# A change to a kernel

A Trainium2 kernel in raw Bass. Each change is traced through the code before it is run; then its result is given, and at the end why.

## The inputs

From the reference program:

~~~python
kernel_name = 'mk_conv_seq_d1_conv_nchw512_ab5a8a'
~~~

The reference program's inputs, by name, type and shape:

~~~text
x: float32 [8, 512, 52, 52]
L0_conv_w_off1: float32 [3, 512, 1, 1]
L0_conv_b_off1: float32 [3]
L0_conv_w1: float32 [256, 512, 1, 1]
L0_conv_b1: float32 [256]
L0_conv_g1: float32 [256]
L0_conv_bb1: float32 [256]
L0_conv_m1: float32 [256]
L0_conv_v1: float32 [256]
L0_conv_w_off2: float32 [27, 256, 3, 3]
L0_conv_b_off2: float32 [27]
L0_conv_w2: float32 [512, 256, 3, 3]
L0_conv_b2: float32 [512]
L0_conv_g2: float32 [512]
L0_conv_bb2: float32 [512]
L0_conv_m2: float32 [512]
L0_conv_v2: float32 [512]
~~~

## The kernel

This version passes the check below. Parts that the changes do not touch are left out, as marked.

~~~python
from contextlib import ExitStack
import numpy as np
import concourse.bass as bass
from concourse import mybir
N_IMAGES, C_OUT, HEIGHT, WIDTH = 8, 512, 52, 52
C_MID = C_OUT // 2
IMAGE = HEIGHT * WIDTH
P = 128
PIXELS = N_IMAGES * IMAGE
TILES = PIXELS // P
CHUNK = 13
CHUNKS = TILES // CHUNK
CHUNK_PX = CHUNK * P
TAPS = 9
PLAN = 5 * TAPS
GROUP_TILES = 4
BLOCK_PX = GROUP_TILES * P
SUPER_TILES = (GROUP_TILES,) * (TILES // GROUP_TILES - 1) + (3, 2)
FIRST_TILE = tuple(sum(SUPER_TILES[:s]) for s in range(len(SUPER_TILES)))
# ... lines 20 to 24 left out
VALS = 3
NEARS = 2
TABLE_ROWS = PIXELS + WIDTH
EPS, SLOPE = 1e-5, 0.1
ROUND = 1.5 * 2.0**23
HALVES = ((0, 6), (6, 7))
# ... lines 31 to 34 left out
TURNS = ((0, 3), (3, 4), (7, 3), (10, 3))
DY = 32
SLOTS = 8
FIRST_ROWS = IMAGE + WIDTH
FIRST_CHUNKS = 4
WHOLE_CHUNKS = 3
# ... lines 41 to 49 stand in the diff
    y, x, first = g % IMAGE // WIDTH, g % WIDTH, g // IMAGE * IMAGE + WIDTH
    where = np.zeros((TILES + 1, P, 3), np.float32)
    where[0, :, 2] = WIDTH
    where[1:] = np.stack([y, x, first], -1).reshape(TILES, P, 3)
# ... lines 54 to 58 left out
def pieces(first, count):
    end = (first // IMAGE + 1) * IMAGE
    kt = C_OUT // P
    if first < end < first + count:
        cut = end - first
        return [(first // IMAGE, first % IMAGE, 0, cut, 0, kt), (first // IMAGE + 1, 0, cut, count - cut, 0, kt)]
    return [(first // IMAGE, first % IMAGE, 0, count, k, k + kt // 2) for k in (0, kt // 2)]
def deformable_kernel(nc, x, w1, norm1, w_off2, w2, norm2_col, b_off1, b_off2, where, tap_at,
# ... lines 67 to 71 left out
    table1 = nc.dram_tensor("table1", [TABLE_ROWS, 2 * C_MID], f32, kind="Internal").ap()
    table2 = nc.dram_tensor("table2", [TABLE_ROWS, 2 * C_MID], f32, kind="Internal").ap()
    plan2 = nc.dram_tensor("plan2", [P, TILES + 1, PLAN], f32, kind="Internal").ap()
    KT1 = C_OUT // P
    KT2 = C_MID // P
    N1 = C_MID + 4
    N_OFF = 3 * TAPS
    SLABS = TAPS * KT2
    NORMS = 5
    with ExitStack() as ctx:
        def sb(name, shape, dt=f32):
            return ctx.enter_context(nc.sbuf_tensor(name, shape, dt))
        def sem(name):
            return ctx.enter_context(nc.semaphore(name))
# ... lines 86 to 89 left out
        norm2_cols = sb("norm2_cols", [P, NORMS, KT1])
        bias2 = sb("bias2", [P, KT1])
        ident = sb("ident", [P, P])
# ... lines 93 to 100 left out
        Y_SIZE = CHUNK * C_MID
        G_SIZE = N_OFF
        AT_Y = B_SIZE
# ... lines 104 to 108 left out
        y_stage = h_other = arena[:, AT_Y:AT_Y + Y_SIZE].rearrange("p (t c) -> p t c", t=CHUNK)
# ... lines 110 to 112 left out
        with ExitStack() as first_only:
            w1_hi, w1_lo = (first_only.enter_context(nc.sbuf_tensor(name, [P, KT1, N1], f32r))
                            for name in ("w1_hi", "w1_lo"))
        z_sb = sb("z_sb", [P, KT1, BLOCK_PX])
        SLOT_SIZE = 4 * C_MID
        AT_W1 = AT_A + KT1 * CHUNK_PX
        IN_H_OTHER = [n for n in range(SLOTS, GATHERS)
                      if AT_Y <= n * SLOT_SIZE and (n + 1) * SLOT_SIZE <= AT_A]
        IN_H_STAGE = [n for n in range(SLOTS, GATHERS)
                      if AT_Y <= n * SLOT_SIZE and (n + 1) * SLOT_SIZE <= AT_A + Y_SIZE and n not in IN_H_OTHER]
        IN_H_T = [n for n in range(SLOTS, GATHERS)
                  if AT_Y <= n * SLOT_SIZE and n not in IN_H_OTHER + IN_H_STAGE]
        IN_Q = [n for n in range(SLOTS, GATHERS) if n * SLOT_SIZE < AT_Y]
        PLACE = [(TILES + n) % SLOTS for n in range(SLOTS)] + IN_H_OTHER + IN_H_STAGE + IN_H_T + IN_Q
        assert len(PLACE) == GATHERS and len(set(PLACE)) == GATHERS
        AT_STAGE = AT_C
        stage = arena[:, AT_STAGE:AT_STAGE + 2 * KT1 * BLOCK_PX].rearrange("p (b k n) -> p b k n", b=2, k=KT1)
        VAL_SIZE = GROUP_TILES * C_MID
        val_first = sb("val_first", [P, VAL_SIZE])
        val_second = arena[:, AT_W1:AT_W1 + VAL_SIZE]
        val_third = arena[:, GATHERS * SLOT_SIZE:GATHERS * SLOT_SIZE + VAL_SIZE]
        assert GATHERS * SLOT_SIZE + VAL_SIZE <= AT_W1
        def val(r, i):
            buffer = (val_first, val_second, val_third)[r % VALS]
            return buffer[:, i * C_MID:(i + 1) * C_MID]
        x_sb = area_a[:, 0:KT1 * CHUNK_PX].rearrange("p (k n) -> p k n", k=KT1)
        w1_sb = area_a[:, KT1 * CHUNK_PX:].rearrange("p (k n) -> p k n", k=KT1)
        h_stage = area_a[:, 0:CHUNK * C_MID].rearrange("p (t c) -> p t c", t=CHUNK)
        h_t = area_a[:, CHUNK * C_MID:CHUNK * C_MID + KT2 * CHUNK_PX].rearrange("p (k n) -> p k n", k=KT2)
        HALF_SLABS = SLABS // 2
        w2_raw = area_b[:, 0:HALF_SLABS * C_OUT].rearrange("p (s n) -> p s n", s=HALF_SLABS)
        at = HALF_SLABS * C_OUT
        norm1_sb = area_b[:, at:at + NORMS * C_MID].rearrange("p (v n) -> p v n", v=NORMS)
        gather1 = area_b[:, 0:SLOTS * 4 * C_MID].rearrange("p (s n) -> p s n", s=SLOTS)
        at = SLOTS * 4 * C_MID
        q_sb = area_b[0:3 * DY + 1, at:at + Q_SIZE]
        X_SLOTS = 4
        x_hi, x_lo = (v[:, :, :, :].rearrange("p b k n -> p (b k n)")[:, 0:X_SLOTS * C_OUT]
                      .rearrange("p (s k n) -> p s k n", s=X_SLOTS, k=KT1) for v in (val_hi, val_lo))
        at = 0
# ... lines 153 to 160 left out
        bias1 = part(C_MID)
# ... lines 162 to 187 left out
        table2_written = [[sem(f"table2_written_{half}{b}") for half in "ab"] for b in range(2)]
        plan_written = sem("plan_written")
        plan_loaded = [sem(f"plan_loaded_{b}") for b in range(2)]
        table1_written = [sem("table_written_a"), sem("table_written_b")]
        chain1 = sem("chain1")
        y_copied = sem("y_copied")
        w2_split = sem("w2_split")
        const_ready = sem("const_ready")
        bias_ready = sem("bias_ready")
        BAND_COUNT = CHUNKS * len(BANDS)
        CHAIN = 6
# ... lines 199 to 201 left out
        def sample_plan(dve, link, gate_ready, om_ready, tiles, raw, slot, wts, rows, gate_count):
# ... lines 203 to 209 left out
            first = where_sb[:, ds(slot, tiles), 2:3]
# ... lines 211 to 220 left out
            link(nc.vector.scalar_tensor_tensor(out=two(hat_near), in0=two(spot), scalar=1.0, in1=two(hat_near),
                                                op0=ALU.add, op1=ALU.min))
            link(nc.vector.tensor_scalar(two(hat_far), two(spot), -1.0, 2.0, ALU.mult, ALU.add))
            link(nc.vector.scalar_tensor_tensor(out=two(hat_far), in0=two(hat_far), scalar=0.0, in1=two(spot),
                                                op0=ALU.max, op1=ALU.min))
            dve.wait_ge(gate_ready, gate_count)
            for v, t in enumerate((hat_near, hat_far)):
                nc.vector.tensor_scalar(wts(v), axis(t, 1), 0.0, None, ALU.max)
                nc.vector.scalar_tensor_tensor(out=wts(2 + v), in0=axis(t, 0), scalar=0.0, in1=m,
                                               op0=ALU.max, op1=ALU.mult)
            link(nc.vector.scalar_tensor_tensor(out=axis(spot, 0), in0=axis(corner, 0), scalar=float(WIDTH),
                                                in1=axis(corner, 1), op0=ALU.mult, op1=ALU.add))
            link(nc.vector.tensor_tensor(rows, axis(spot, 0), first, ALU.add))
        def linker(dve, done):
            count = [0]
            def link(ins):
                count[0] += 1
                ins.then_inc(done, 1)
                dve.wait_ge(done, count[0])
# ... lines 240 to 255 stand in the diff
            const_loaded = sem("const_loaded")
            x_loaded = [sem(f"x_loaded_{q}") for q in range(4)]
            raw_loaded = [sem("raw_loaded_a"), sem("raw_loaded_b")]
# ... lines 259 to 261 left out
            root_ready = sem("root_ready")
            var_ready = sem("var_ready")
# ... lines 264 to 269 stand in the diff
            CONSTS = 8
            PLANS = ((0, PLANNED), (PLANNED, TILES - PLANNED))
            X_SLOT = [j % X_SLOTS for j in range(CHUNK - 1)] + [2]
            X_BACK = [next(b for b in range(1, CHUNK) if X_SLOT[(j - b) % CHUNK] == X_SLOT[j])
                      for j in range(CHUNK)]
            MOST_BACK = max(X_BACK)
# ... lines 276 to 282 stand in the diff
                sp.dma_start(norm1_sb, norm1.unsqueeze(0).to_broadcast([P, NORMS, C_MID]))\
                    .then_inc(first_loaded, 16)
                for c in range(CHUNKS):
                    for quarter, (j, n) in enumerate(QUARTERS):
                        if c:
                            sp.wait_ge(x_split, CHUNK * (c - 1) + j + n)
                        for image, px, o, count, k0, k1 in pieces(c * CHUNK_PX + j * P, n * P):
                            sp.dma_start(x_sb[:, k0:k1, j * P + o:j * P + o + count],
                                         x[image].rearrange("(k p) n -> p k n", p=P)[:, k0:k1, px:px + count])\
                                .then_inc(x_loaded[quarter], 16)
                        if c == 0 and quarter == 0:
                            for dst, src in (
                                (norm2_cols[:, :, :], norm2_col),
# ... lines 296 to 298 left out
                                (ident[:, :], identity),
                                (where_sb, where),
                            ):
                                sp.dma_start(dst, src).then_inc(const_loaded, 16)
                            for k in range(KT2):
                                sp.dma_start(woff_sb[:, k, :, :],
                                             w_off2[:, k * P:(k + 1) * P, :].rearrange("x p n -> p x n"))\
# ... lines 306 to 312 stand in the diff
                for table in (table1, table2):
# ... lines 314 to 320 stand in the diff
                    pool.dma_start(w2_raw, w2[part_no * HALF_SLABS * P:(part_no + 1) * HALF_SLABS * P, :]
                                   .rearrange("(s p) n -> p s n", p=P)).then_inc(raw_loaded[part_no], 16)
# ... lines 323 to 334 stand in the diff
                                    start=(k == 0 and a is x_hi and b is w1_hi),
                                    stop=(k == KT1 - 1 and a is x_lo))
                        last.then_inc(x_used, 1)
                pe.wait_ge(y_copied, TILES + 6)
            def on_scalar(act, near):
                def root(norm, nth):
                    act.wait_ge(var_ready, nth)
                    nc.scalar.activation(norm[:, 1, :], norm[:, 1, :], ACT.Sqrt).then_inc(root_ready, 1)
                def upper(c, j):
                    for quarter, (j0, _) in enumerate(QUARTERS):
                        if j == j0:
# ... lines 346 to 349 left out
                def copy_y(c, j, written=True):
                    for half, (j0, n) in enumerate(HALVES):
                        if j == j0:
                            act.wait_ge(table1_written[half], (c + 1) * 32)
                    act.wait_ge(x_used, c * CHUNK + j + 1 + MOST_BACK)
                    nc.scalar.activation(y_stage[:, j, :], y_bank(j)[:, 0:C_MID], ACT.Copy)
                    nc.scalar.activation(offsets1[:, ds(c * CHUNK + j, 1), :],
                                         y_bank(j)[:, C_MID:C_MID + 3].unsqueeze(1), ACT.Copy).then_inc(y_copied, 1)
# ... lines 358 to 370 stand in the diff
                            copy_y(c, j - 2, written=not last)
                        elif not first:
                            copy_y(c - 1, CHUNK - 2 + j)
                        if first and j == 3:
# ... lines 375 to 402 stand in the diff
                def variance(norm):
                    nc.vector.tensor_scalar(norm[:, 1, :], norm[:, 1, :], EPS, None, ALU.add)\
                        .then_inc(var_ready, 1)
                dve.sem_inc(om_ready, 1)
# ... lines 407 to 424 stand in the diff
                        dve.wait_ge(raw_loaded[part_no], 16)
                    hi, lo = w2_hi[:, slab, :], w2_lo[:, slab, :]
                    link(nc.vector.tensor_copy(hi, w2_raw[:, s, :]))
                    nc.vector.tensor_tensor(lo, w2_raw[:, s, :], hi.bitcast(f32), ALU.subtract)\
                        .then_inc(w2_split, 1)
                def lower(c, j):
                    dve.wait_ge(hi_ready, c * CHUNK + j + 1)
                    nc.vector.tensor_tensor(x_lo[:, X_SLOT[j], :, :], x_tile(j),
                                            x_hi[:, X_SLOT[j], :, :].bitcast(f32), ALU.subtract)\
                        .then_inc(x_split, 1)
                def plan(nth):
                    tile0, n = PLANS[nth]
                    dve.wait_ge(y_copied, tile0 + n + 6)
# ... lines 438 to 441 left out
                        dve.wait_ge(chain1, nth * PLAN_STEPS_1 + steps[0])
                    sample_plan(dve, link_in_plan, gate_ready, om_ready, n, offsets1[:, tile0:tile0 + n, :],
# ... lines 444 to 461 stand in the diff
                def constants(part_no):
                    if part_no == 0:
                        for dy in range(3):
                            rows = slice(dy * DY, (dy + 1) * DY)
                            nc.vector.tensor_copy(turner[rows, 0:DY], ident[rows, dy * DY:(dy + 1) * DY])
# ... lines 467 to 476 left out
                        nc.vector.memset(q_sb[3 * DY:3 * DY + 1, :], 1.0).then_inc(const_ready, 1)
                chunk(0, first=True, slabs=range(0, 4))
# ... lines 479 to 488 stand in the diff
            gathered = [sem(f"gathered1_{s}") for s in range(SLOTS)]
            near_scaled = sem("near1_scaled")
# ... lines 491 to 498 left out
            hat_ready = sem("hat_ready")
            DRAIN = 14
# ... lines 501 to 506 stand in the diff
            def pair_tiles(pair):
                c, k = divmod(pair, PAIRS)
# ... lines 509 to 512 left out
            def pair_bank(pair):
                at = 512 * (3 + pair % 2)
                return psum_t[:, at:at + 512].rearrange("p (k n) -> p k n", k=KT2)
            def conv_bank(band):
                at = 512 * (1 + band % 2)
                return psum_t[0:3 * DY, at:at + BAND]
            offs = psum_t[:, 0:512].rearrange("p (t n) -> p t n", n=DY)
            def near_bank(t):
                at = 512 * (6 if t < NEAR_AHEAD else 5 + t % 2)
                return psum_t[:, at:at + 2 * C_MID]
# ... lines 523 to 528 left out
            def band_pieces(band, dy):
                pieces, first = [], 0
                for r in range(BAND_ROWS):
                    row = (band * BAND_ROWS + r) % HEIGHT
                    if (dy, row) in ((0, HEIGHT - 1), (2, 0)):
                        pieces += [(first, r, False), (r, r + 1, True)]
                        first = r + 1
# ... lines 536 to 546 left out
            def on_sync(sp):
                for c in range(CHUNKS):
                    n = plan_tiles(c)
                    sp.wait_ge(chain2, (c + 1) * (CHAIN + 1))
                    sp.wait_ge(hat_ready, c + 1)
                    sp.dma_start(plan2[:, c * CHUNK:c * CHUNK + n, :], plan_sb[:, 0:n, :]).then_inc(plan_written, 16)
                    if c == 1:
                        sp.wait_ge(plan_written, 16)
                        for s in range(2):
                            load_plan(sp, s)
            def on_gpsimd(pool):
# ... lines 558 to 563 left out
                for t in range(TILES):
                    if t == PLANNED:
                        pool.wait_ge(chain1, 2 * PLAN_STEPS_1)
                    if t == 0 or chunks_for(t) > chunks_for(t - 1):
                        for half in range(2):
                            pool.wait_ge(table1_written[half], (chunks_for(t) + 1) * 32)
                    if t >= SLOTS:
                        pool.wait_ge(sampled1, t + 1 - SLOTS)
                    pool.sem_inc(gather_cleared, 1)
                    nc.gpsimd.indirect_dma_start(
                        gather1[:, t % SLOTS, :], None,
                        table1[0:image_end(t) + WIDTH, :], bass.IndirectOffsetOnAxis(ap=index1[:, t:t + 1], axis=0))\
                        .then_inc(gathered[t % SLOTS], 16)
            def on_tensor(pe, begin_transpose):
                def transpose_h(pair):
                    c, j, n = pair_tiles(pair)
                    pe.wait_ge(h_ready, tiles_to(pair))
                    if pair >= 2:
                        pe.wait_ge(h_t_ready, tiles_to(pair - 2))
# ... lines 583 to 589 stand in the diff
                    if nth == 0:
                        pe.wait_ge(h_t_ready, last_tile(band) + 1)
                        if band >= 2:
                            pe.wait_ge(folded, folds_to(band - 2))
                    out_rows = conv_bank(band).rearrange("p (r x) -> p r x", x=WIDTH)
                    to, at, w = max(1 - dx, 0), max(dx - 1, 0), WIDTH - abs(dx - 1)
                    b = band % len(BANDS)
                    for kt in range(KT2):
                        h_rows = h_t[:, kt, b * BAND:(b + 1) * BAND].rearrange("p (r x) -> p r x", x=WIDTH)
                        last = nc.tensor.matmul(out_rows[:, :, to:to + w], woff_sb[:, kt, dx, :],
                                                h_rows[:, :, at:at + w],
                                                start=(nth == 0 and kt == 0), stop=(nth == 2 and kt == KT2 - 1))
                    if nth == 2:
                        last.then_inc(convolved, 1)
                def turn(band):
                    c, b = divmod(band, len(BANDS))
                    first, n = TURNS[b]
# ... lines 607 to 613 left out
                    for i in range(first, first + n):
                        last = nc.tensor.matmul(offs[:, i, 0:N_OFF], q_sb[:, q_cols((i - 1) * P, P)],
                                                turner[:, 0:N_OFF], start=True, stop=True)
                    last.then_inc(turned, 1)
                pe.wait_ge(const_ready, 1)
                for t in range(TILES + DRAIN):
                    if t in PAIR_AT:
                        transpose_h(PAIR_AT[t])
# ... lines 622 to 626 left out
                    if t - PLACED in BAND_AT:
                        turn(BAND_AT[t - PLACED])
                pe.wait_ge(chain2, (CHUNKS - 1) * (CHAIN + 1) + 1)
# ... lines 630 to 637 stand in the diff
                        act.wait_ge(chain1, (1 + t // PLANNED) * PLAN_STEPS_1)
                    act.wait_ge(gathered[t % SLOTS], (t // SLOTS + 1) * 16)
                    if 1 <= t < NEAR_AHEAD:
                        act.wait_ge(lines_ready, t)
                    if t > NEAR_AHEAD:
                        act.wait_ge(lines_ready, t - 1)
                    nc.scalar.activation(near_bank(t), gather1[:, t % SLOTS, 0:2 * C_MID], ACT.Identity,
                                         scale=weights1[:, 0, t:t + 1]).then_inc(near_scaled, 1)
# ... lines 646 to 652 left out
                def fold_band(band, dy):
# ... lines 654 to 657 left out
                    rows = slice(dy * DY, (dy + 1) * DY)
                    for r0, r1, outside in band_pieces(band, dy):
                        n = (r1 - r0) * WIDTH
                        to = q_sb[rows, q_cols(b * BAND + (r0 + 1 - dy) * WIDTH, n)]
                        source = zeros[rows, 0:n] if outside else conv_bank(band)[rows, r0 * WIDTH:r1 * WIDTH]
                        nc.scalar.activation(to, source, ACT.Copy).then_inc(folded, 1)
# ... lines 664 to 675 left out
                def hats(c):
# ... lines 677 to 680 left out
                    nc.scalar.activation(wide(hat_near, n), wide(spot, n), ACT.Abs,
                                         bias=plus_half[:, 0:1]).then_inc(hat_half, 1)
                    nc.scalar.activation(wide(hat_far, n), wide(spot, n), ACT.Abs,
                                         bias=minus_half[:, 0:1]).then_inc(hat_half, 1)
                    for v, hat in enumerate((hat_near, hat_far)):
# ... lines 686 to 688 left out
                        last = nc.scalar.activation(axis(hat, n, 0), axis(hat, n, 0), ACT.Relu,
                                                    scale=-1.0, bias=plus_one[:, 0:1])
                    last.then_inc(hat_ready, 1)
                def run(late_modulation):
                    act.wait_ge(const_ready, 1)
                    for t in range(TILES + DRAIN):
                        if NEAR_AHEAD <= t + 1 < TILES:
                            near(t + 1)
                        if t - 2 in PAIR_AT:
                            copy_h_t(PAIR_AT[t - 2])
                        if t == PLAN_AT - 1:
# ... lines 700 to 704 left out
                        if 1 <= c < CHUNKS:
# ... lines 706 to 709 left out
                            if j == 12:
                                hats(c - 1)
                        for half, (j0, n) in enumerate(HALVES):
# ... lines 713 to 720 stand in the diff
                                act.wait_ge(upper_added, TILES)
                            begin_unit(t - TILES - 1)
                    begin_upper()
                    modulation(CHUNKS - 1)
                    hats(CHUNKS - 1)
                return near, run
            def on_vector(dve, begin_units):
                def add_far(t):
                    dve.wait_ge(near_scaled, t + 1)
                    nc.vector.scalar_tensor_tensor(
                        out=gather1[:, t % SLOTS, 0:2 * C_MID], in0=gather1[:, t % SLOTS, 2 * C_MID:4 * C_MID],
                        scalar=weights1[:, 1, t:t + 1], in1=near_bank(t), op0=ALU.mult, op1=ALU.add)\
# ... lines 733 to 738 stand in the diff
                        if j == HALVES[half][0] and c >= 2:
                            dve.wait_ge(table2_written[c % 2][half], written_to(c % 2, c))
# ... lines 741 to 752 stand in the diff
                        .then_inc(sampled1, 1)
# ... lines 754 to 760 stand in the diff
                    ins.then_inc(chain2, 1)
                    dve.wait_ge(chain2, nth)
                def place(c):
                    n, at = plan_tiles(c), c * (CHAIN + 1)
# ... lines 765 to 770 left out
                    link(nc.vector.tensor_tensor(s.rearrange("p t (a k) -> p t a k", k=TAPS),
                                                 offs[:, 0:n, 0:2 * TAPS].rearrange("p t (a k) -> p t a k", k=TAPS),
                                                 yx, ALU.add), at + 1)
                    link(nc.vector.tensor_scalar(k, s, -0.5, HEIGHT - 1.5, ALU.max, ALU.min), at + 2)
                    link(nc.vector.tensor_scalar(k, k, ROUND, ROUND, ALU.add, ALU.subtract), at + 3)
                    link(nc.vector.tensor_tensor(s, s, k, ALU.subtract), at + 4)
                    link(nc.vector.scalar_tensor_tensor(out=axis(corner, n, 0), in0=axis(corner, n, 0),
                                                        scalar=float(WIDTH), in1=axis(corner, n, 1),
                                                        op0=ALU.mult, op1=ALU.add), at + 5)
# ... lines 780 to 782 left out
                def modulate(c):
                    n = plan_tiles(c)
                    m = gate[:, 0:n * TAPS].rearrange("p (t k) -> p t k", k=TAPS)
                    dve.wait_ge(hat_ready, c + 1)
                    for v, hat in enumerate((hat_near, hat_far)):
# ... lines 788 to 804 stand in the diff
                            place(c - 1)
                        if j == 1 and c >= 2:
                            modulate(c - 2)
                    modulate(CHUNKS - 2)
# ... lines 809 to 815 stand in the diff
            copied = [sem(f"table2_copied_{b}") for b in range(COPY_SEMS)]
            stored = [sem(f"stored_{b}") for b in range(2)]
# ... lines 818 to 829 left out
            def tiles_of(r):
                return SUPER_TILES[r // TAPS] if 0 <= r < ALL_TAPS else GROUP_TILES
            def unit(r, i):
                if r < 0:
                    return GROUP_TILES * r + i
# ... lines 835 to 846 left out
            def landing(r, i):
                at = PLACE[slot(r, i)] * SLOT_SIZE
# ... lines 849 to 859 left out
            def weight(r, i, v):
                at = v * TAPS + r % TAPS
# ... lines 862 to 875 left out
            def image_end(s):
                last = (FIRST_TILE[s] + SUPER_TILES[s]) * P - 1
# ... lines 878 to 885 left out
            def residual_of(s):
                first = FIRST_TILE[s] * P
                count = SUPER_TILES[s] * P
                end = (first // IMAGE + 1) * IMAGE
# ... lines 890 to 893 left out
            def on_sync(sp):
# ... lines 895 to 905 left out
                def wait_copy(n):
                    sp.wait_ge(copied[n % COPY_SEMS], (n // COPY_SEMS + 1) * 16)
# ... lines 908 to 916 left out
                def wait_copies_for(s):
                    end = image_end(s) + WIDTH + 1
# ... lines 919 to 921 left out
                def store(s):
                    count, parts = residual_of(s)
                    for oc in range(KT1):
                        sp.wait_ge(finished, s * KT1 + oc + 1)
# ... lines 926 to 929 left out
                sp.wait_ge(plan_written, CHUNKS * 16)
                sp.wait_ge(chain2, PLACES)
                for b in range(2):
                    for half in range(2):
                        sp.wait_ge(table2_written[b][half], written_to(b, CHUNKS))
                for n in range(2):
                    sp.wait_ge(sampled, GATHERS + n * GROUP_TILES)
                    load_x(n)
                    copy(n)
                for s in range(1, SUPERS):
                    if s + 1 < SUPERS:
                        sp.wait_ge(sampled, FIRST_TILE[s] * TAPS)
# ... lines 942 to 945 left out
                    sp.wait_ge(stored[(s - 1) % 2], stores[(s - 1) % 2])
# ... lines 947 to 949 left out
                sp.wait_ge(stored[(SUPERS - 1) % 2], stores[(SUPERS - 1) % 2])
            def on_gpsimd(pool):
                def step(r):
                    if r % TAPS == 0:
                        pool.wait_ge(plan_loaded[plan_of(r)], (r // ROUND_TAPS + 1) * 16)
                    for i in range(tiles_of(r)):
# ... lines 956 to 958 left out
                        elif u < SLOTS:
                            if u == 0:
                                for b in range(2):
                                    for half in range(2):
                                        pool.wait_ge(table2_written[b][half], written_to(b, FIRST_CHUNKS))
                            pool.wait_ge(sampled1, TILES - SLOTS + u + 1)
                        elif PLACE[u] == IN_H_OTHER[0]:
                            pool.wait_ge(h_transposed, (CHUNKS - 1) * CHUNK)
                            for half in range(2):
                                pool.wait_ge(table2_written[1][half], written_to(1, CHUNKS))
                        elif PLACE[u] == IN_H_STAGE[0]:
                            for half in range(2):
                                pool.wait_ge(table2_written[0][half], written_to(0, CHUNKS))
                            pool.wait_ge(h_transposed, TILES)
# ... lines 973 to 976 left out
                        rows = table2[0:image_end(r // TAPS) + WIDTH, :]
                        pool.sem_inc(gather_cleared, 1)
# ... lines 979 to 985 left out
            def on_scalar(act):
# ... lines 987 to 1003 left out
                def evacuate(it, r, oc):
                    n = tiles_of(r) * P
                    act.wait_ge(multiplied, acc_to(it, r, oc))
                    if exists(it, r - TAPS):
                        act.wait_ge(finished, (super_of(it, r) - 1) * KT1 + oc + 1)
                    nc.scalar.activation(z_sb[:, oc, 0:n], psum_acc[:, oc, 0:n], ACT.Identity,
                                         scale=norm2_cols[:, 0, oc:oc + 1],
                                         bias=bias2[:, oc:oc + 1]).then_inc(evacuated, 1)
# ... lines 1012 to 1029 left out
            def on_vector(dve):
                def add_far(it, r, i):
                    dve.wait_ge(near_scaled, units_to(it, r, i))
                    nc.vector.scalar_tensor_tensor(out=landing(r, i)[:, 0:2 * C_MID],
                                                   in0=landing(r, i)[:, 2 * C_MID:4 * C_MID],
                                                   scalar=weight(r, i, 1), in1=psum_near[:, unit(r, i) % NEARS, :],
                                                   op0=ALU.mult, op1=ALU.add).then_inc(lines_ready, 1)
                def add_line(it, r, i):
                    dve.wait_ge(line_scaled, units_to(it, r, i))
                    v = val(r, i)
                    nc.vector.scalar_tensor_tensor(out=v, in0=landing(r, i)[:, C_MID:2 * C_MID],
                                                   scalar=weight(r, i, 3), in1=v,
                                                   op0=ALU.mult, op1=ALU.add).then_inc(sampled, 1)
# ... lines 1043 to 1048 left out
                def relu(it, r, oc):
                    n = tiles_of(r) * P
                    dve.wait_ge(evacuated, super_of(it, r) * KT1 + oc + 1)
# ... lines 1052 to 1054 left out
                def residual(it, r, oc):
# ... lines 1056 to 1059 left out
                    dve.wait_ge(activated, super_of(it, r) * KT1 + oc + 1)
                    nc.vector.tensor_tensor(stage[:, b, oc, 0:n], z_sb[:, oc, 0:n], stage[:, b, oc, 0:n],
                                            ALU.add).then_inc(finished, 1)
                def begin_units():
# ... lines 1064 to 1085 left out
            def on_tensor(pe):
                def transpose(it, r):
# ... lines 1088 to 1090 left out
                    for i in range(tiles_of(r)):
                        for kt in range(KT2):
                            last = nc.tensor.transpose(psum_val[:, kt, i * P:(i + 1) * P],
                                                       val(r, i)[:, kt * P:(kt + 1) * P], ident[:, :])
                    last.then_inc(transposed, 1)
                def multiply(it, r):
                    n, k = tiles_of(r) * P, r % TAPS
                    pe.wait_ge(lo_ready, taps_to(it, r))
                    for oc in range(KT1):
                        if k == 0 and exists(it, r - 1):
                            pe.wait_ge(evacuated, (super_of(it, r) - 1) * KT1 + oc + 1)
                        for kt in range(KT2):
                            w = k * KT2 + kt
                            for a, b in ((w2_hi, val_hi), (w2_hi, val_lo), (w2_lo, val_hi)):
                                last = nc.tensor.matmul(
# ... lines 1106 to 1108 left out
                        last.then_inc(multiplied, 1)
# ... lines 1110 to 1116 left out
        first_sync, first_gpsimd, first_tensor, first_scalar, first_vector = first_stage()
        second_sync, second_gpsimd, second_tensor, second_scalar, second_vector = second_stage()
# ... lines 1119 to 1121 left out
        def _(sp):
            first_sync(sp)
            second_sync(sp)
            third_sync(sp)
# ... lines 1126 to 1137 left out
        def _(act):
            begin_unit, begin_upper, go_on = third_scalar(act)
            near, second = second_scalar(act, begin_unit, begin_upper)
            late_modulation = first_scalar(act, near)
            second(late_modulation)
            go_on()
# ... lines 1144 to 1151 stand in the diff
def kernel(**inputs):
    import concourse.bacc as bacc
    from concourse.bass_utils import run_bass_kernel_spmd as run
    a = {k.removeprefix("L0_conv_"): np.asarray(v) for k, v in inputs.items()}
    where, tap_at = pixel_constants()
    arrays = {
# ... lines 1158 to 1161 left out
        .reshape(3, C_MID, 3 * DY),
        "w2": a["w2"].transpose(2, 3, 1, 0).reshape(TAPS * C_MID, C_OUT),
# ... lines 1164 to 1179 left out
~~~

## The check

Each version is built for the chip and then run in the instruction-level simulator with its race detector on. The run must end, and the outputs must be finite and agree with the reference within bounds. A version can fail by a data race, a semaphore race, a deadlock, NaN or inf, wrong values, a read of memory that it has not written, or a refusal by the build. The simulator fills memory that was never written with NaN and refuses most reads of bytes that still belong to an earlier tile.

## Change 1, to the kernel above

~~~diff
--- before.py
+++ after.py
@@ -41,9 +41,14 @@
 COPY_ROWS = 512
 COPY_SEMS = 4
 PLANNED = CHUNK * TAPS
-NEAR_AHEAD = 4
-FAR_AHEAD = 3
-PLAN_AT = 6
+EARLY = 8
+EARLY_AT = (CHUNKS - 2) * CHUNK + 3
+NEAR_AHEAD = EARLY + 4
+FAR_AHEAD = EARLY + 3
+PLAN_AT = EARLY + 6
+NEAR_SLOT = {EARLY_AT + 2 * t: t for t in range(EARLY)}
+NEAR_SLOT.update({TILES - 4 + n: EARLY + n for n in range(4)})
+FAR_SLOT = {at + 1: t for at, t in NEAR_SLOT.items() if at + 1 < TILES}
 BEGUN = 2 * GROUP_TILES
 def pixel_constants():
     g = np.arange(PIXELS)
@@ -240,16 +245,19 @@
             return link, count
         def copies_of(c):
             return 2 if c < WHOLE_CHUNKS else 1
+        def stored_runs(c, half):
+            j0, n = HALVES[half]
+            cuts = [j0] + [at for at in (GROUP_TILES, EARLY) if c == 0 and j0 < at < j0 + n] + [j0 + n]
+            return [(a, b - a) for a, b in zip(cuts, cuts[1:])]
         def written_to(b, chunks):
-            return sum(copies_of(c) * 16 for c in range(b, chunks, 2))
+            return sum(copies_of(c) * len(stored_runs(c, 0)) * 16 for c in range(b, chunks, 2))
         def load_plan(sp, s):
             n, t = SUPER_TILES[s], FIRST_TILE[s]
             sp.dma_start(plan_in[:, s % 2, 0:n, :], plan2[:, t + 1:t + 1 + n, :]).then_inc(plan_loaded[s % 2], 16)
-        def table_writes(eng, table, source, c, half, written, copies=2):
-            j, n = HALVES[half]
+        def table_writes(eng, table, source, c, j, n, written, copies=2):
             for row, col in ((WIDTH, 0), (0, C_MID))[:copies]:
                 dst = table[ds(c * CHUNK_PX + row + j * P, n * P), col:col + C_MID]
-                eng.dma_start(dst.rearrange("(t p) c -> p t c", p=P), source[:, j:j + n, 0:C_MID])\
+                eng.dma_start(dst.rearrange("(t p) c -> p t c", p=P), source)\
                     .then_inc(written, 16)
         def first_stage():
             first_loaded = sem("first_loaded")
@@ -264,6 +272,7 @@
             edge_cleared = sem("edge_cleared")
             edge_written = sem("edge_written")
             w1_scaled = sem("w1_scaled")
+            bias_shifted = sem("bias_shifted")
             om_ready = sem("om_ready")
             gate_ready = sem("gate_ready")
             setup = sem("setup")
@@ -276,7 +285,7 @@
             def x_tile(j):
                 return x_sb[:, :, j * P:(j + 1) * P]
             def y_bank(j):
-                b = j % 7
+                b = (*range(6), *range(6), 3)[j]
                 return psum_t[:, 512 * b:512 * b + N1]
             def on_sync(sp):
                 sp.dma_start(w1_sb, w1.rearrange("(k p) n -> p k n", p=P)).then_inc(first_loaded, 16)
@@ -306,7 +315,7 @@
                                     .then_inc(const_loaded, 16)
                 for half, (j0, n) in enumerate(HALVES):
                     sp.wait_ge(y_copied, (CHUNKS - 1) * CHUNK + 6 + j0 + n)
-                    table_writes(sp, table1, y_stage, CHUNKS - 1, half, table1_written[half])
+                    table_writes(sp, table1, y_stage[:, j0:j0 + n, :], CHUNKS - 1, j0, n, table1_written[half])
             def on_gpsimd(pool):
                 nc.gpsimd.memset(offsets1_flat[:, 0:C_MID], 0.0).then_inc(edge_cleared, 1)
                 pool.wait_ge(edge_cleared, 1)
@@ -314,7 +323,7 @@
                     for row, col in ((0, 0), (PIXELS, C_MID)):
                         pool.dma_start(table[row:row + WIDTH, col:col + C_MID], offsets1_flat[0:WIDTH, 0:C_MID])\
                             .then_inc(edge_written, 16)
-                pool.wait_ge(w1_scaled, 1)
+                pool.wait_ge(w1_scaled, KT1)
                 for part_no in range(2):
                     if part_no:
                         pool.wait_ge(w2_split, HALF_SLABS)
@@ -323,12 +332,13 @@
                 pool.wait_ge(edge_written, 64)
             def on_tensor(pe):
                 pe.sem_inc(x_used, MOST_BACK)
-                pe.wait_ge(w1_scaled, 1)
                 with pe.Fori(0, CHUNKS) as c:
                     for j in range(CHUNK):
                         pe.wait_ge(x_split, c * CHUNK + j + 1)
-                        pe.wait_ge(y_copied, c * CHUNK + j + 1)
+                        pe.wait_ge(y_copied, c * CHUNK + {3: 6, CHUNK - 1: 6 + 10}.get(j, j + 1))
                         for k in range(KT1):
+                            if j == 0:
+                                pe.wait_ge(w1_scaled, k + 1)
                             for a, b in ((x_hi, w1_hi), (x_hi, w1_lo), (x_lo, w1_hi)):
                                 last = nc.tensor.matmul(
                                     y_bank(j), a[:, X_SLOT[j], k, :], b[:, k, :],
@@ -358,13 +368,13 @@
                     for half, (j0, n) in enumerate(HALVES):
                         if written and j == j0 + n - 1:
                             act.wait_ge(y_copied, c * CHUNK + 6 + j0 + n)
-                            table_writes(act, table1, y_stage, c, half, table1_written[half])
+                            table_writes(act, table1, y_stage[:, j0:j0 + n, :], c, j0, n, table1_written[half])
                 def modulation(nth):
                     n = PLANS[nth][1]
                     act.wait_ge(om_ready, nth + 2)
                     nc.scalar.activation(gate[:, 0:n].unsqueeze(2), offsets_of(n)[:, :, 2:3], ACT.Sigmoid)\
                         .then_inc(gate_ready, 1)
-                def chunk(c, first=False, plans=False, last=False):
+                def chunk(c, first=False, plans=False, early=False, last=False):
                     for j in range(CHUNK):
                         upper(c, j)
                         if j >= 2:
@@ -375,28 +385,30 @@
                             root(norm2_cols, 2)
                         if plans and j == 8:
                             modulation(0)
-                        if last and j >= CHUNK - NEAR_AHEAD:
-                            near(j - (CHUNK - NEAR_AHEAD))
+                        if early and c * CHUNK + j in NEAR_SLOT:
+                            near(NEAR_SLOT[c * CHUNK + j])
                 root(norm1_sb, 1)
                 act.sem_inc(y_copied, 6)
                 for half in range(2):
                     act.sem_inc(table1_written[half], 32)
                 act.wait_ge(edge_written, 64)
                 chunk(0, first=True)
-                with act.Fori(1, CHUNKS - 2) as c:
+                with act.Fori(1, CHUNKS - 3) as c:
                     chunk(c)
-                act.wait_ge(w1_scaled, 1)
+                act.wait_ge(bias_shifted, 1)
                 nc.scalar.activation(bias_psum, bias1, ACT.Copy).then_inc(bias_ready, 1)
-                chunk(CHUNKS - 2, plans=True)
-                chunk(CHUNKS - 1, last=True)
+                chunk(CHUNKS - 3, plans=True)
+                chunk(CHUNKS - 2, early=True)
+                chunk(CHUNKS - 1, early=True, last=True)
                 for j in (CHUNK - 2, CHUNK - 1):
                     copy_y(CHUNKS - 1, j, written=False)
                 return lambda: modulation(1)
-            def on_vector(dve, add_far):
+            def on_vector(dve, sample_early):
                 link, count = linker(dve, setup)
-                def fold(norm, bias):
+                def factor(norm):
                     link(nc.vector.reciprocal(norm[:, 1, :], norm[:, 1, :]))
                     link(nc.vector.tensor_tensor(norm[:, 0, :], norm[:, 0, :], norm[:, 1, :], ALU.mult))
+                def shift(norm, bias):
                     link(nc.vector.tensor_tensor(bias, norm[:, 4, :], norm[:, 2, :], ALU.subtract))
                     link(nc.vector.tensor_tensor(bias, bias, norm[:, 0, :], ALU.mult))
                     link(nc.vector.tensor_tensor(bias, bias, norm[:, 3, :], ALU.add))
@@ -407,18 +419,19 @@
                 dve.wait_ge(first_loaded, 32)
                 variance(norm1_sb)
                 dve.wait_ge(root_ready, 1)
-                fold(norm1_sb, bias1)
-                for k in range(KT1):
-                    last = nc.vector.tensor_tensor(w1_sb[:, k, 0:C_MID], w1_sb[:, k, 0:C_MID],
-                                                   norm1_sb[:, 0, :], ALU.mult)
-                link(last)
-                link(nc.vector.tensor_copy(w1_hi[:, :, :], w1_sb))
-                nc.vector.tensor_tensor(w1_lo[:, :, :], w1_sb, w1_hi[:, :, :].bitcast(f32), ALU.subtract).then_inc(w1_scaled, 1)
+                factor(norm1_sb)
+                def split_w1(k):
+                    link(nc.vector.tensor_tensor(w1_sb[:, k, 0:C_MID], w1_sb[:, k, 0:C_MID],
+                                                 norm1_sb[:, 0, :], ALU.mult))
+                    link(nc.vector.tensor_copy(w1_hi[:, k, :], w1_sb[:, k, :]))
+                    nc.vector.tensor_tensor(w1_lo[:, k, :], w1_sb[:, k, :], w1_hi[:, k, :].bitcast(f32),
+                                            ALU.subtract).then_inc(w1_scaled, 1)
                 def fold_norm2():
                     dve.wait_ge(const_loaded, 16 * CONSTS)
                     variance(norm2_cols)
                     dve.wait_ge(root_ready, 2)
-                    fold(norm2_cols, bias2[:, :])
+                    factor(norm2_cols)
+                    shift(norm2_cols, bias2[:, :])
                 def split_w2(slab):
                     part_no, s = divmod(slab, HALF_SLABS)
                     if s == 0:
@@ -444,18 +457,26 @@
                                 tile0 + 1, lambda q: weights1[:, q, tile0:tile0 + n].unsqueeze(2),
                                 index1[:, tile0:tile0 + n].unsqueeze(2), nth + 1)
                     assert steps[0] == PLAN_STEPS_1, steps
-                def chunk(c, first=False, plans=False, last=False, slabs=()):
+                def chunk(c, first=False, plans=False, early=False, slabs=()):
                     slabs = list(slabs)
                     for j in range(CHUNK):
+                        if first and j == 0:
+                            split_w1(0)
                         lower(c, j)
+                        if first and j == 0:
+                            for k in range(1, KT1):
+                                split_w1(k)
+                        if first and j == 2:
+                            shift(norm1_sb, bias1)
+                            dve.sem_inc(bias_shifted, 1)
                         if first and j == 3:
                             fold_norm2()
                         if plans and j in (0, 2, 4):
                             constants((0, 2, 4).index(j))
                         if plans and j == 7:
                             plan(0)
-                        if last and j >= CHUNK - FAR_AHEAD:
-                            add_far(j - (CHUNK - FAR_AHEAD))
+                        if early:
+                            sample_early(c * CHUNK + j)
                         if slabs and j % 2 == 0 and not (first and j < 6):
                             split_w2(slabs.pop(0))
                     assert not slabs
@@ -479,10 +500,11 @@
                 chunk(1, slabs=range(4, 9))
                 chunk(2, slabs=range(9, 16))
                 chunk(3, slabs=range(16, 18))
-                with dve.Fori(4, CHUNKS - 2) as c:
+                with dve.Fori(4, CHUNKS - 3) as c:
                     chunk(c)
-                chunk(CHUNKS - 2, plans=True)
-                chunk(CHUNKS - 1, last=True)
+                chunk(CHUNKS - 3, plans=True)
+                chunk(CHUNKS - 2, early=True)
+                chunk(CHUNKS - 1, early=True)
                 return lambda: plan(1)
             return on_sync, on_gpsimd, on_tensor, on_scalar, on_vector
         def second_stage():
@@ -501,6 +523,11 @@
             PLACED = 9
             def h_buf(c):
                 return h_other[:, :, :] if c % 2 else h_stage
+            def h_tiles(c, j, n):
+                if c == 0 and j < EARLY:
+                    buffer = (val_first, val_second)[j // GROUP_TILES]
+                    return buffer.rearrange("p (t c) -> p t c", c=C_MID)[:, j % GROUP_TILES:j % GROUP_TILES + n, :]
+                return h_buf(c)[:, j:j + n, :]
             PAIRS = (CHUNK + 1) // 2
             PAIR_AT = {c * CHUNK + min(2 * k + 1, CHUNK - 1): c * PAIRS + k
                        for c in range(CHUNKS) for k in range(PAIRS)}
@@ -583,7 +610,7 @@
                     for i in range(n):
                         for kt in range(KT2):
                             last = nc.tensor.transpose(pair_bank(pair)[:, kt, i * P:(i + 1) * P],
-                                                       h_buf(c)[:, j + i, kt * P:(kt + 1) * P], ident[:, :])
+                                                       h_tiles(c, j + i, 1)[:, 0, kt * P:(kt + 1) * P], ident[:, :])
                     last.then_inc(h_transposed, n)
                 def convolve(band, nth):
                     dx = (1, 0, 2)[nth]
@@ -630,8 +657,6 @@
                 pe.wait_ge(gate_ready, CHUNKS)
             def on_scalar(act, begin_unit, begin_upper):
                 def near(t):
-                    if t == 0:
-                        act.wait_ge(y_copied, 6 + (CHUNKS - 1) * CHUNK + 7)
                     if t == NEAR_AHEAD:
                         act.wait_ge(y_copied, 6 + TILES)
                     if t in (0, PLANNED):
@@ -713,8 +738,10 @@
                             end = t - 1 - (j0 + n)
                             if end >= 0 and end % CHUNK == 0 and end // CHUNK < CHUNKS:
                                 act.wait_ge(h_ready, end + j0 + n)
-                                table_writes(act, table2, h_buf(end // CHUNK), end // CHUNK, half,
-                                             table2_written[end // CHUNK % 2][half], copies_of(end // CHUNK))
+                                c = end // CHUNK
+                                for j, rows in stored_runs(c, half):
+                                    table_writes(act, table2, h_tiles(c, j, rows), c, j, rows,
+                                                 table2_written[c % 2][half], copies_of(c))
                         if 0 <= t - TILES - 1 < BEGUN:
                             if t == TILES + 1:
                                 act.wait_ge(lines_ready, TILES)
@@ -733,6 +760,8 @@
                         .then_inc(lines_ready, 1)
                 def add_upper(t):
                     c, j = divmod(t, CHUNK)
+                    if t == 0:
+                        dve.wait_ge(bias_ready, 1)
                     for half in range(2):
                         if j == HALVES[half][0] and c == 1:
                             dve.wait_ge(table1_written[half], (CHUNKS + 1) * 32)
@@ -741,12 +770,12 @@
                             dve.wait_ge(h_transposed, (c - 2) * CHUNK + HALVES[half][0] + HALVES[half][1])
                     dve.wait_ge(lines_ready, t + 1)
                     nc.vector.scalar_tensor_tensor(
-                        out=h_buf(c)[:, j, :], in0=gather1[:, t % SLOTS, 0:C_MID],
+                        out=h_tiles(c, j, 1)[:, 0, :], in0=gather1[:, t % SLOTS, 0:C_MID],
                         scalar=weights1[:, 2, t:t + 1], in1=bias_psum, op0=ALU.mult, op1=ALU.add)\
                         .then_inc(upper_added, 1)
                 def add_lower(t):
                     dve.wait_ge(upper_added, t + 1)
-                    v = h_buf(t // CHUNK)[:, t % CHUNK, :]
+                    v = h_tiles(t // CHUNK, t % CHUNK, 1)[:, 0, :]
                     nc.vector.scalar_tensor_tensor(
                         out=v, in0=gather1[:, t % SLOTS, C_MID:2 * C_MID],
                         scalar=weights1[:, 3, t:t + 1], in1=v, op0=ALU.mult, op1=ALU.add)\
@@ -754,7 +783,7 @@
                 def activate(pair):
                     c, j, n = pair_tiles(pair)
                     dve.wait_ge(sampled1, tiles_to(pair))
-                    v = h_buf(c)[:, j:j + n, :]
+                    v = h_tiles(c, j, n)
                     nc.vector.scalar_tensor_tensor(out=v, in0=v, scalar=SLOPE, in1=v,
                                                    op0=ALU.mult, op1=ALU.max).then_inc(h_ready, n)
                 def link(ins, nth):
@@ -788,17 +817,16 @@
                         last = nc.vector.tensor_tensor(planned(c, n, 2 + v), axis(hat, n, 0), m, ALU.mult)
                     last.then_inc(chain2, 1)
                 def run(late_plan):
-                    dve.wait_ge(bias_ready, 1)
-                    for t in range(TILES + 1):
+                    for t in range(EARLY, TILES + 1):
                         if t == PLAN_AT:
                             late_plan()
                         if FAR_AHEAD <= t < TILES:
                             add_far(t)
-                        if t:
+                        if t > EARLY:
                             add_lower(t - 1)
                         if t < TILES:
                             add_upper(t)
-                        if t - 1 in PAIR_AT:
+                        if t > EARLY and t - 1 in PAIR_AT:
                             activate(PAIR_AT[t - 1])
                         c, j = divmod(t, CHUNK)
                         if j == 11 and c:
@@ -809,7 +837,16 @@
                     begin_units()
                     place(CHUNKS - 1)
                     modulate(CHUNKS - 1)
-                return add_far, run
+                def sample_early(at):
+                    if at in FAR_SLOT:
+                        add_far(FAR_SLOT[at])
+                        if FAR_SLOT[at] < EARLY:
+                            add_upper(FAR_SLOT[at])
+                    if at - 1 in FAR_SLOT and FAR_SLOT[at - 1] < EARLY:
+                        add_lower(FAR_SLOT[at - 1])
+                    if at - 2 in FAR_SLOT and FAR_SLOT[at - 2] < EARLY and FAR_SLOT[at - 2] in PAIR_AT:
+                        activate(PAIR_AT[FAR_SLOT[at - 2]])
+                return sample_early, run
             return on_sync, on_gpsimd, on_tensor, on_scalar, on_vector
         def third_stage():
             x_loaded = [sem(f"residual_loaded_{b}") for b in range(2)]
@@ -1144,8 +1181,8 @@
         @block.vector
         def _(dve):
             begin_units, go_on = third_vector(dve)
-            add_far, second = second_vector(dve, begin_units)
-            late_plan = first_vector(dve, add_far)
+            sample_early, second = second_vector(dve, begin_units)
+            late_plan = first_vector(dve, sample_early)
             second(late_plan)
             go_on()
 PLAN_STEPS_1 = 11
~~~

### Trace

1. The diff, hunk by hunk.
 - Constants: EARLY=8, EARLY_AT=11*13+3=146, NEAR_AHEAD=12, FAR_AHEAD=11, PLAN_AT=14, and two slot maps.
 - `stored_runs`, `written_to`, `table_writes`: DMA runs and counts on table2_written; the source is now passed as a slice.
 - New semaphore `bias_shifted`.
 - `y_bank`: banks 0-5, 0-5, 3.
 - Pool waits w1_scaled for KT1; PE waits on w1_scaled per k and has new y_copied thresholds.
 - Scalar `chunk`: near() at NEAR_SLOT; the Fori is one shorter; plans move to chunk 10.
 - Vector: `fold` splits into `factor` and `shift`; w1 is split per k; `sample_early` is new.
 - `h_tiles`: tiles 0-7 of chunk 0 go to val_first and val_second.
 - Transpose, stores, add_upper, add_lower and activate use h_tiles; `run` starts at 8.

2. Slot maps. NEAR_SLOT is 146,148,...,160 for tiles 0..7, then 165..168 for 8..11. FAR_SLOT is 147,...,161 for 0..7, then 166,167,168 for 8,9,10. The run does add_far from t=11 and near from 12, so every tile is covered once. add_lower(7) falls at 162 and activate(pair 3, tile 7) at 163. In `run`, add_lower starts at 8 and activate of t-1=7 is excluded. The counts are complete.

3. y banks. y_copied starts at 6, so a wait for c*13+v means c*13+v-6 tiles copied. At j=0 (bank 0) the previous user is tile c*13-7, and c*13-5 tiles are copied. At j=3 (bank 3) the previous user is c*13-1; threshold 6 gives c*13 copied. At j=5 the previous is c*13-2, with c*13 copied. At j=6..11 the previous is j-6, and j-5 tiles of the chunk are copied. At j=12 (bank 3) the previous is j=9; threshold 16 gives 10 copied. Each reuse is ordered. The scalar engine copies j=9 at its iteration 11, before upper(12), so no cycle arises there. For c=0, j=3 the threshold 6 is met at the start.

4. Bank 6. No y tile uses it any more, so near(0..11) may write it. `act.wait_ge(lines_ready, t)` for t=1..11 holds near(t) until far(t-1) has read it. near(12) takes bank 5 after y_copied 6+TILES. near(13) takes bank 6 and waits lines_ready 12. Closed.

5. Progress. near(1) at 148 waits far(0), which DVE issues at 147 after lower(147); upper(147) precedes it on scalar. near(8) at 165 needs gather 8, which needs sampled1>=1, given at 148. Gather 0 needs plan(0), now in chunk 10, whose wait is y_copied>=117+6, long met. No cycle appears.

6. table2 counts. stored_runs(0,0) cuts 0,4,6 and stored_runs(0,1) cuts 6,8,13, two runs each. The half-0 length used in written_to therefore serves both halves, at 2*2*16=64 for chunk 0. Pairs start at even j, so none straddles tile 4 or tile 8.

7. w1 split. PE at j=0 waits w1_scaled k+1 before reading slab k; split_w1(0) comes before lower(0,0). The shift ends with a linked wait before `dve.sem_inc(bias_shifted, 1)`. norm1_sb lies in area_b at 9*512=4608 onward, after w2_raw, so the pool's load does not touch it before the shift in chunk 0, j=2.

8. New home of tiles 4-7: `val_second = arena[:, AT_W1:AT_W1 + VAL_SIZE]`, the bytes of w1_sb. Its last reads are DVE's own in chunk 0, while the first write is add_upper(4) at 155. x_sb ends at KT1*CHUNK_PX=6656, and h_t ends at 3328+3328=6656. Both stop where val_second starts. This half is sound.

9. New home of tiles 0-3: val_first. Who owns those bytes during stage one? `with ExitStack() as first_only:` allocates w1_hi and w1_lo, and the block ends before `z_sb = sb("z_sb", [P, KT1, BLOCK_PX])`. Leaving the context frees the space, so later tensors lie over it. N1=256+4=260, so each of w1_hi and w1_lo is 4*260*4=4160 bytes per partition, 8320 together. z_sb is 4*512*4=8192 bytes. The next allocation printed, with no omitted line between, is `val_first = sb("val_first", [P, VAL_SIZE])`, 4096 bytes. With the region starting at X, w1_lo spans X+4160..X+8320, z_sb spans X..X+8192, and val_first starts at X+8192. The overlap is 128 bytes: val_first[:,0:32] over the last 32 columns of w1_lo slab k=3, columns 228..259. That covers 28 conv channels and the offset columns.

10. Does anything keep the two lifetimes apart? In the earlier code val_first was first written in the third stage, after the y matmuls. Now sample_early(147) calls add_upper(0), whose out is `h_tiles(c, j, 1)[:, 0, :]`, meaning val_first[:,0:256]. Its waits are bias_ready, lines_ready>=1, and for c=0 no wait on x_used or y_copied. On PE, tile 147 is released by x_split from lower(147), which DVE issues just before add_far(0) and add_upper(0). Its matmul (x_hi, w1_lo) with k=3 reads the same bytes. add_upper(0) reaches neither that matmul's x_used nor a later copy. PE reads and DVE write are unordered.

11. After that, tiles 148..168 would multiply by overwritten w1_lo columns; add_lower(0) and activate(0) write there again, beside PE's tiles 148 and onward. Values would be disturbed too, though the race comes first. One reservation is the placement of the allocator: a bump or first-fit placement both give X+8192, since the hole left by z_sb joins the free space after it.

12. Weighing. Banks, counts, slots and stores close. The finding is the write of val_first[:,0:32] in chunk 11 over w1_lo, still read by PE through chunk 12. It holds on every schedule because no semaphore orders the pair. The forecast is a data race reported between DVE's add_upper(0) and PE's y matmul, with wrong values behind it as the second possibility.

Verdict before the run: it fails with a data race (chance of passing: 10 in 100).

### Result

The version read memory that it had not written, or went out of bounds.

~~~text
RuntimeError: Attempt to read data for sbuf tensor w1_lo (id: 19) accessed memory that's potentially conflicting with
  - val_first (line 88, 
~~~

## Trying a fix

Steps 9 and 10 found this fault: the message's `w1_lo` read meets `val_first` on the 128 bytes from X+8192 to X+8320, written by `add_upper(0)`. Its list is cut after `val_first`. Reserving 2080 - 2048 = 32 columns between `z_sb` and `val_first` separates them.

~~~diff
--- before.py
+++ after.py
@@ -120,4 +120,5 @@
                             for name in ("w1_hi", "w1_lo"))
         z_sb = sb("z_sb", [P, KT1, BLOCK_PX])
+        sb("w1_tail", [P, 2 * KT1 * N1 - KT1 * BLOCK_PX])
         SLOT_SIZE = 4 * C_MID
         AT_W1 = AT_A + KT1 * CHUNK_PX
~~~

With the spacer, `val_first` starts at X+8320, exactly where `w1_lo` ends; `z_sb` still overlays the split weights but is written only in the third stage. Tiles 4 to 7 in `val_second` are already clear. The spacer may raise the SBUF total by 128 bytes, and left-out allocations could leave less than that. A later race in the early sampling may also have been hidden. Its waits look closed, so passing is more likely than not. Chance of passing: 77 in 100.

The patched version passed the check.

The run confirms that 32 reserved columns remove the refused read, with no race behind it; it does not show which tile's matmul tripped it, and the patched version was not run on a chip. The patch cures the overlap and adds no order. It gives up no part of the change, at most 128 bytes per partition. That the space suffices was a guess at left-out allocations, which the build bore out.

## Why change 1 failed

The deciding rule, that most reads of bytes another tensor has taken are refused, comes from the check and the message. Before the change, `val_first` was first written in the third stage, after the last y matmul, so the shared bytes did no harm. A chip would be harmed as well: by the code's layout, later tiles would multiply by h values in place of weights (not run).

The trace in hindsight. Steps 9 and 10 reached the right bytes and the right pair. Step 12 chose the wrong kind of failure, claiming that the race "holds on every schedule because no semaphore orders the pair". A missing order makes a race possible; it does not make it the first thing met.

Step 11 already held the certain event, that later tiles read overwritten columns, and dismissed it with "though the race comes first", which nothing had checked. The order of `lower` and `sample_early` in the vector `chunk`, with `pe.wait_ge(x_split, c * CHUNK + j + 1)`, places the write to `val_first` before the reads of tiles 148 to 168. The check's own text warns of refused reads where bytes belong to another tile than the one read (it names an earlier tile), and the message shows the refusal for a read of `w1_lo` that meets the later `val_first`. Only the matmuls of tiles 145 to 147 are left unordered with the first write: `near(0)` follows `copy_y` of tile 144, and the printed waits of `add_upper(0)` reach no later y matmul. Step 10 named tile 147 alone. Step 12's second possibility, wrong values, overlooked that refusal too.

The banks, slots and run counts of steps 2 to 6 recount correctly, and the patched version passed with them unchanged.

To carry over. When a change moves the first write of a buffer to an earlier stage, add up in bytes which freed tensors it lies over and find their last read. If some of those reads are ordered after the new write, forecast the refused read, unless reads left unordered with the write are met first as a race.
